# A change to a kernel

A Trainium2 kernel in raw Bass. Each change is traced through the code before it is run; then its result is given, and at the end why.

## The inputs

The reference program's inputs, by name, type and shape:

~~~text
x: float32 [6250, 256]
src: int32 [200000]
dst: int32 [200000]
edge_weight: float32 [200000]
L0_gnn_W1: float32 [256, 64]
L0_gnn_b1: float32 [64]
L0_gnn_W2: float32 [64, 32]
L0_gnn_b2: float32 [32]
L0_gnn_Wd1: float32 [32, 64]
L0_gnn_bd1: float32 [64]
L0_gnn_Wd2: float32 [64, 256]
L0_gnn_bd2: float32 [256]
L0_ffn_Wr: float32 [256, 8]
L0_ffn_W1s: float32 [256, 1024]
L0_ffn_b1s: float32 [1024]
L0_ffn_W2s: float32 [1024, 256]
L0_ffn_b2s: float32 [256]
L0_ffn_W1p: float32 [8, 256, 1024]
L0_ffn_b1p: float32 [8, 1024]
L0_ffn_W2p: float32 [8, 1024, 256]
L0_ffn_b2p: float32 [8, 256]
~~~

## The kernel

This version passes the check below. Parts that the changes do not touch are left out, as marked.

~~~python
import concourse.bass as bass
from concourse import mybir
from contextlib import ExitStack
def gnn_moe_kernel(nc, x, src, dst, ew, gw1, gb1, gw2, gb2, wd1, bd1, wd2, bd2,
                   wr, w1s, b1s, w2s, b2s, w1p, b1p, w2p, b2p, out):
    f32, i32, u32, bf16 = mybir.dt.float32, mybir.dt.int32, mybir.dt.uint32, mybir.dt.bfloat16
    ALU, ACT, AX = mybir.AluOpType, mybir.ActivationFunctionType, mybir.AxisListType
    P = 128
    N, D = x.shape
    E = src.shape[0]
    H, L = gw2.shape
    NE = wr.shape[1]
    F = w1s.shape[1]
    KD, KF = D // P, F // P
    NB = -(-N // P)
    NP = NB * P
    LASTB = N - (NB - 1) * P
    UC, UD, UQ = 8, 28, 4
    NTILE = -(-E // (P * 2 * 56)) * 112
    RB = -(-NTILE // P)
    NQ4 = NTILE // UQ
    assert NTILE % (2 * UC) == 0 and NTILE % (2 * UD) == 0
    FULL = E // P
    REST = E - FULL * P
    TS = 7
    NT = NB // TS
    assert NB == NT * TS and NE == 8
    EPS = 1e-5
# ... lines 29 to 66 stand in the diff
            rows = [c1.enter_context(nc.sbuf_tensor(f"rows{k}", [P, RB, P], f32)) for k in range(3)]
            irow = c1.enter_context(nc.sbuf_tensor("irow", [P, RB, P], i32))
            mm = c1.enter_context(nc.sbuf_tensor("mm", [P, 2, RB], f32))
            mmg = c1.enter_context(nc.sbuf_tensor("mmg", [RB, 2, P // UQ], f32))
            mmi = c1.enter_context(nc.sbuf_tensor("mmi", [RB, 2, P // UQ], i32))
            q4 = c1.enter_context(nc.sbuf_tensor("q4", [1, 2, RB * P // UQ], i32))
            q4f = c1.enter_context(nc.sbuf_tensor("q4f", [1, 2, NQ4], f32))
            nvf = c1.enter_context(nc.sbuf_tensor("nvf", [1, 4, NTILE // UC], f32))
            rest = c1.enter_context(nc.sbuf_tensor("rest", [P, NTILE], f32))
            iotai = c1.enter_context(nc.sbuf_tensor("iotai", [P, P + NB], i32))
            zer = c1.enter_context(nc.sbuf_tensor("zer", [1, NTILE // UC], f32))
            s_pad, s_src, s_dst, s_ew = sem("pad_set"), sem("src_in"), sem("dst_in"), sem("ew_in")
            s_x, s_xpad, s_conv, s_id = sem("x_in"), sem("xpad_set"), sem("rows_ready"), sem("consts_set")
            s_tp, s_ev, s_mm, s_mmt = sem("edges_transposed"), sem("edges_copied"), sem("minmax_ready"), sem("minmax_transposed")
            s_blk, s_sd, s_sl, s_ch, s_ch2, s_srcc = sem("blocks_ready"), sem("span_stored"), sem("span_loaded"), sem("vchain"), sem("pchain"), sem("src_used")
            block = c1.enter_context(nc.Block())
            RBF = FULL // P
            RR = FULL - RBF * P
            xb = x[0:(NB - 1) * P, :].rearrange("(b p) d -> p b d", p=P)
            @block.sync
            def _(sp):
                def load(dst_t, src_d, s):
                    sp.dma_start(dst_t[:, 0:RBF, :], src_d[0:RBF * P * P].rearrange("(b p j) -> p b j", p=P, j=P)).then_inc(s, 16)
                    sp.dma_start(dst_t[0:RR, RBF, :], src_d[RBF * P * P:FULL * P].rearrange("(p j) -> p j", j=P)).then_inc(s, 16)
# ... lines 91 to 94 left out
                load(rows[2], ew, s_ew)
# ... lines 96 to 98 left out
                for q in range(4):
                    a, b = q * (NB - 1) // 4, (q + 1) * (NB - 1) // 4
                    sp.dma_start(xr[:, a:b, :], xb[:, a:b, :]).then_inc(s_x, 16)
                sp.dma_start(xr[0:LASTB, NB - 1, :], x[(NB - 1) * P:N, :]).then_inc(s_x, 16)
                sp.wait_ge(s_blk, 1)
                for m in range(2):
                    sp.dma_start(span_dram[m, :].rearrange("(b k) -> b k", b=RB), mmi[:, m, :]).then_inc(s_sd, 16)
# ... lines 106 to 109 left out
            def _(pool):
                pool.memset(ident[:, :], 0.0)
                pool.memset(ones[:, :], 1.0)
                pool.memset(half[:, :], -0.5)
                pool.memset(zer[:, :], 0.0)
                pool.memset(tri[:, :], 1.0)
                pool.memset(valid[:, :], 1.0)
                pool.iota(iotai[:, 0:P], pattern=[[1, P]], base=0, channel_multiplier=0)
                pool.iota(iotai[:, P:P + NB], pattern=[[P, NB]], base=0, channel_multiplier=0).then_inc(s_ch2, 1)
                pool.wait_ge(s_ch2, 1)
                pool.affine_select(out=tri[:, :], in_=tri[:, :], compare_op=ALU.is_gt, fill=0.0,
                                   base=0, pattern=[[1, P]], channel_multiplier=-1)
                pool.affine_select(out=valid[:, :], in_=valid[:, :], compare_op=ALU.is_ge, fill=0.0,
                                   base=LASTB - 1, pattern=[[0, 1]], channel_multiplier=-1)
                pool.affine_select(out=ident[:, :], in_=ident[:, :], compare_op=ALU.not_equal, fill=1.0,
                                   base=0, pattern=[[-1, P]], channel_multiplier=1).then_inc(s_id, 1)
            @block.vector
            def _(v):
                n = [0]
                def link(ins):
                    n[0] += 1
                    ins.then_inc(s_ch, 1)
                    v.wait_ge(s_ch, n[0])
                v.memset(irow[:, RBF, :], N - 1).then_inc(s_pad, 1)
                v.memset(rows[2][:, RBF, :], 0.0).then_inc(s_pad, 1)
# ... lines 135 to 158 left out
                for tab, u in zip(spans, (UC, UD)):
                    G = NTILE // u
                    first, last, before, more = (nvf[:, k, 0:G] for k in range(4))
# ... lines 162 to 181 left out
                for t in range(NB):
                    last = v.bn_stats(stat[:, t, :], xr[:, t, :])
                link(last)
                for t in range(NB):
                    last = v.bn_aggr(mv[:, t, :], stat[:, t, :])
# ... lines 187 to 206 left out
        def edge_pass(name, C, stride, U, table, dt):
# ... lines 208 to 211 left out
            with ExitStack() as c:
                oh = [c.enter_context(nc.sbuf_tensor(f"oh{k}_{name}", [P, U, P], dt)) for k in range(3)]
                rel = c.enter_context(nc.sbuf_tensor(f"rel_{name}", [P, 3, U], f32))
                cols = c.enter_context(nc.sbuf_tensor(f"cols_{name}", [P, 2, 2, U], f32))
                if deg:
                    msg = c.enter_context(nc.sbuf_tensor(f"msg_{name}", [P, 2, U, 4], dt))
                else:
                    idx = c.enter_context(nc.sbuf_tensor(f"idx_{name}", [P, 2, U], u32))
                    msg = c.enter_context(nc.sbuf_tensor(f"msg_{name}", [P, 2, U, C], f32))
# ... lines 221 to 240 left out
                    def _(pool):
                        with nc.gpsimd.Fori(0, groups // 2) as i:
                            for s in range(2):
                                pool.wait_ge(s_idx, i * 2 + s + 1)
                                pool.sem_inc(s_turn, 1)
                                for j in range(U):
                                    pool.indirect_dma_start(out=msg[:, s, j, :], out_offset=None, in_=table,
                                                            in_offset=bass.IndirectOffsetOnAxis(ap=idx[:, s, j:j + 1], axis=0)).then_inc(s_g[s], 16)
# ... lines 249 to 330 left out
            def _(pool):
                pow_neg_half(pool, rstd[:, :], tmp[:, :]).then_inc(a, 1)
# ... lines 333 to 336 left out
            def _(v):
                v.tensor_reduce(dis[:, :], sums[:, 0:NB * 4].rearrange("p (b c) -> p b c", c=4), AX.X, ALU.add).then_inc(c_, 1)
                v.wait_ge(c_, 1)
                v.tensor_scalar(tmp[:, :], dis[:, :], 1e-12, None, ALU.max).then_inc(a, 1)
                v.wait_ge(a, 1)
                v.tensor_scalar(dis[:, :], dis[:, :], 0.0, None, ALU.is_gt).then_inc(c_, 1)
                v.wait_ge(b, 1)
                v.wait_ge(c_, 2)
                v.tensor_tensor(dis[:, :], dis[:, :], mv[:, :, 1], ALU.mult)
            @block.gpsimd
            def _(pool):
                pool.wait_ge(a, 1)
                pow_neg_half(pool, mv[:, :, 1], tmp[:, :]).then_inc(b, 1)
        pow_phase("deg", degrees)
        def normalise(block, name, s_extra=None):
            s_n, s_t, s_e = sem(f"normed_{name}"), sem(f"transposed_{name}"), sem(f"xT_{name}")
            @block.vector
            def _(v):
                with nc.vector.Fori(0, NT) as i:
                    for j in range(TS):
                        t = i * TS + j
                        v.wait_ge(s_t, t + 1)
                        v.tensor_scalar(xn[:, 0, :], xr[:, bass.ds(t, 1), :].rearrange("p a d -> p (a d)"),
                                        mv[:, bass.ds(t, 1), 0:1].rearrange("p a b -> p (a b)"),
                                        rstd[:, bass.ds(t, 1)], ALU.subtract, ALU.mult).then_inc(s_n, 1)
            @block.tensor
            def _(pe):
                pe.sem_inc(s_t, 1)
                with nc.tensor.Fori(0, NT) as i:
                    for j in range(TS):
                        t = i * TS + j
                        pe.wait_ge(s_n, t + 1)
                        pe.wait_ge(s_e, t + 1)
                        for k in range(KD):
                            last = pe.transpose(bank[0][:, k * P:(k + 1) * P], xn[:, 0, k * P:(k + 1) * P], ident[:, :])
                        last.then_inc(s_t, 1)
            @block.scalar
            def _(act):
                act.sem_inc(s_e, 1)
                with nc.scalar.Fori(0, NT) as i:
                    for j in range(TS):
                        t = i * TS + j
                        act.wait_ge(s_t, t + 2)
                        act.activation(xT[:, :, bass.ds(t * P, P)], bank[0][:, 0:KD * P].rearrange("p (k c) -> p k c", k=KD),
                                       ACT.Copy).then_inc(s_e, 1)
# ... lines 382 to 384 left out
        def make_table(name, K, pieces, lhsT_of, w_tile, C, table):
            with ExitStack() as c:
# ... lines 387 to 389 left out
                def _(pe):
                    for t in range(NB):
                        if t >= 2:
                            pe.wait_ge(s_s, t - 1)
                        for k in range(pieces):
                            last = pe.matmul(bank[t % 2][:, 0:C], lhsT_of(k, t), w_tile[0:K, k, :], start=(k == 0), stop=(k == pieces - 1))
                        last.then_inc(s_h, 1)
                @block.vector
                def _(v):
                    for t in range(NB):
                        v.wait_ge(s_h, t + 1)
                        v.tensor_scalar(acc[:, t * C:(t + 1) * C], bank[t % 2][:, 0:C], dis[:, t:t + 1], None, ALU.mult).then_inc(s_s, 1)
                @block.sync
                def _(sp):
                    sp.wait_ge(s_s, NB)
                    sp.dma_start(table.rearrange("(b p) c -> p b c", p=P), acc_of(C)).then_inc(s_d, 16)
                    sp.wait_ge(s_d, 16)
        with ExitStack() as cg:
            w1t = cg.enter_context(nc.sbuf_tensor("gw1_sb", [P, KD, H], f32))
            w2t = cg.enter_context(nc.sbuf_tensor("gw2_sb", [H, 1, L], f32))
# ... lines 410 to 414 left out
            with ExitStack() as c:
                s_w = sem("gnn_weights_in")
                block = c.enter_context(nc.Block())
                @block.sync
                def _(sp):
# ... lines 420 to 431 left out
            def finish_conv(name, C, brow):
                with ExitStack() as c:
                    s_c, s_t, s_e = sem(f"relu_{name}"), sem(f"hT_psum_{name}"), sem(f"hT_{name}")
                    block = c.enter_context(nc.Block())
                    @block.vector
                    def _(v):
                        a = acc_of(C)
                        v.tensor_tensor(a, sums[:, 0:NB * C].rearrange("p (b c) -> p b c", c=C), dis[:, :].unsqueeze(2).broadcast_to([P, NB, C]), ALU.mult).then_inc(s_c, 1)
                        v.wait_ge(s_c, 1)
                        v.tensor_tensor(a, a, brow[:, :].unsqueeze(1).broadcast_to([P, NB, C]), ALU.add).then_inc(s_c, 1)
                        v.wait_ge(s_c, 2)
                        v.tensor_scalar(a, a, 0.0, None, ALU.max).then_inc(s_c, 1)
                    @block.tensor
                    def _(pe):
                        pe.wait_ge(s_c, 3)
                        for q, t0 in enumerate(range(0, NB, 4)):
                            if q >= 2:
                                pe.wait_ge(s_e, q - 1)
                            for t in range(t0, min(t0 + 4, NB)):
                                last = pe.transpose(bank[q % 2][0:C, (t - t0) * P:(t - t0 + 1) * P], acc[:, t * C:(t + 1) * C], ident[:, :])
                            last.then_inc(s_t, 1)
                    @block.scalar
                    def _(act):
                        for q, t0 in enumerate(range(0, NB, 4)):
                            w = min(4, NB - t0) * P
                            act.wait_ge(s_t, q + 1)
                            act.activation(hT[0:C, t0 * P:t0 * P + w], bank[q % 2][0:C, 0:w], ACT.Copy).then_inc(s_e, 1)
            finish_conv("c1", H, b1row)
            make_table("g2", H, 1, lambda k, t: hT[0:H, t * P:(t + 1) * P], w2t, L, g2_dram)
            edge_pass("c2", L, L, UC, g2_dram, f32)
            finish_conv("c2", L, b2row)
            with ExitStack() as c:
                s_d, s_dr, s_y, s_sg, s_x1, s_st = sem("d_psum"), sem("d_relu"), sem("xhat_psum"), sem("sigmoid"), sem("x1"), sem("stats2")
                s_one, s_pw = sem("ones_row"), sem("rstd2")
                sg = c.enter_context(nc.sbuf_tensor("sg", [P, 2, D], f32))
                block = c.enter_context(nc.Block())
                dT = xT[:, 1, :]
                NQ = -(-NP // 512)
                @block.tensor
                def _(pe):
                    for q in range(NQ):
# ... lines 473 to 475 left out
                        pe.matmul(bank[q % 2][0:H, 0:w], wd1t[:, :], hT[0:L, q * 512:q * 512 + w], start=True, stop=True).then_inc(s_d, 1)
                    pe.wait_ge(s_one, 1)
                    pe.wait_ge(s_dr, NQ)
                    for t in range(NB):
                        if t >= 2:
                            pe.wait_ge(s_sg, t - 1)
                        pe.matmul(bank[2 + t % 2][:, 0:D], dT[0:H + 1, t * P:(t + 1) * P], wd2t[:, :], start=True, stop=True).then_inc(s_y, 1)
                @block.scalar
                def _(act):
                    for q in range(NQ):
                        w = min(512, NP - q * 512)
                        act.wait_ge(s_d, q + 1)
                        act.activation(dT[0:H, q * 512:q * 512 + w], bank[q % 2][0:H, 0:w], ACT.Relu, bias=bd1c[:, :]).then_inc(s_dr, 1)
                    for t in range(NB):
                        act.wait_ge(s_y, t + 1)
                        if t >= 2:
                            act.wait_ge(s_x1, t - 1)
                        act.activation(sg[:, t % 2, :], bank[2 + t % 2][:, 0:D], ACT.Sigmoid).then_inc(s_sg, 1)
                @block.vector
                def _(v):
                    v.memset(dT[H:H + 1, :], 1.0).then_inc(s_one, 1)
                    for t in range(NB):
                        v.wait_ge(s_sg, t + 1)
                        v.tensor_tensor(xr[:, t, :], xr[:, t, :], sg[:, t % 2, :], ALU.add).then_inc(s_x1, 1)
                    v.wait_ge(s_x1, NB)
                    for t in range(NB):
                        last = v.bn_stats(stat[:, t, :], xr[:, t, :])
                    last.then_inc(s_st, 1)
                    v.wait_ge(s_st, 1)
                    for t in range(NB):
                        last = v.bn_aggr(mv[:, t, :], stat[:, t, :])
                    last.then_inc(s_st, 1)
                    v.wait_ge(s_st, 2)
                    v.tensor_scalar(tmp[:, :], mv[:, :, 1], EPS, None, ALU.add).then_inc(s_st, 1)
                @block.gpsimd
                def _(pool):
                    pool.wait_ge(s_st, 3)
                    pow_neg_half(pool, rstd[:, :], tmp[:, :]).then_inc(s_pw, 1)
# ... lines 514 to 535 stand in the diff
                sp.dma_start(wrt[:, :, :], wr.rearrange("(k p) e -> p k e", p=P)).then_inc(s_w, 16)
                sp.dma_start(b1r[0:NE * KF, :], b1p.rearrange("e (k p) -> (e k) p", p=P)).then_inc(s_w, 16)
# ... lines 538 to 543 stand in the diff
                pe.wait_ge(s_w, 48)
                pe.transpose(bank[1][:, 0:(NE + 1) * KF], b1r[:, :], ident[0:(NE + 1) * KF, 0:(NE + 1) * KF]).then_inc(s_bt, 1)
                for t in range(NB):
# ... lines 547 to 556 stand in the diff
                def link(ins):
                    n[0] += 1
                    ins.then_inc(s_ch, 1)
                    v.wait_ge(s_ch, n[0])
                v.wait_ge(s_bt, 1)
                v.tensor_copy(b1t[:, :], bank[1][:, 0:(NE + 1) * KF])
                v.wait_ge(s_l, 1)
                link(v.tensor_copy(lg[:, :, :], bank[0][:, 0:NB * NE].rearrange("p (t e) -> p t e", e=NE)))
                for t in range(NB):
                    last = v.max(m8[:, t, :], lg[:, t, :])
                link(last)
                for t in range(NB):
                    last = v.max_index(i8[:, t, :], m8[:, t, :], lg[:, t, :])
                link(last)
                link(v.tensor_copy(i8f[:, :, :], i8[:, :, 0:2]))
                link(v.tensor_tensor(dl[:, :, 0], m8[:, :, 0], m8[:, :, 1], ALU.subtract))
# ... lines 573 to 671 stand in the diff
def kernel(**inputs):
    import numpy as _np
    import concourse.bacc as _bacc
    from concourse import mybir as _mybir
    from concourse.bass_utils import run_bass_kernel_spmd as _run
    nc = _bacc.Bacc("TRN2", target_bir_lowering=False, num_devices=1)
    arrays, args = {}, []
    for name in _INS:
        a = _np.ascontiguousarray(inputs[name])
        arrays[f"in_{name}_dram"] = a
        args.append(nc.dram_tensor(f"in_{name}_dram", a.shape, _mybir.dt.from_np(a.dtype), kind="ExternalInput").ap())
    shape = inputs['x'].shape
    args.append(nc.dram_tensor("out_0_dram", tuple(shape), _mybir.dt.float32, kind="ExternalOutput").ap())
    gnn_moe_kernel(nc, *args)
    r = _run(nc, [arrays], core_ids=[0])
    return r.results[0]["out_0_dram"]
~~~

## The check

Each version is built for the chip and then run in the instruction-level simulator with its race detector on. The run must end, and the outputs must be finite and agree with the reference within bounds. A version can fail by a data race, a semaphore race, a deadlock, NaN or inf, wrong values, a read of memory that it has not written, or a refusal by the build. The simulator fills memory that was never written with NaN and refuses most reads of bytes that still belong to an earlier tile. The race detector takes semaphore waits and drains, with what follows from them, as order. Queue order serves between TensorE's matmuls and transposes, except in the row-tile case below; on another engine it does not order a compute instruction's write after an earlier compute instruction's read, whatever the distance. It also counts as data races, when nothing orders them, two engines on one PSUM bank and 32-partition quadrant, reads included; two matmuls from different row tiles of one tiling mode into one bank and quadrant; and two Pool instructions in which different Q7 cores both read or both write the same 16 partitions, the cores being counted from each operand's start partition. A wait on an engine's compute instruction covers its earlier compute instructions. Most reads of SBUF or PSUM bytes last written under another tensor's name are refused, padding included.

## Change 1, to the kernel above

~~~diff
--- before.py
+++ after.py
@@ -29,38 +29,48 @@
     g1_dram = nc.dram_tensor("g1_table", (NP, H), f32).ap()
     g2_dram = nc.dram_tensor("g2_table", (NP, L), f32).ap()
     span_dram = nc.dram_tensor("span_scratch", (2, RB * P // UQ), i32).ap()
-    vb_dram = None
+    UT = 2 * P
+    UMAX = N * 2 // UT + NE
+    x_dram = nc.dram_tensor("expert_rows", ((UMAX + 1) * UT, D), f32).ap()
+    y_dram = nc.dram_tensor("expert_results", ((UMAX + 1) * UT, D), f32).ap()
     with ExitStack() as ctx:
+        graph = ExitStack()
         def sb(name, shape, dt=f32):
             return ctx.enter_context(nc.sbuf_tensor(name, shape, dt))
+        def sbg(name, shape, dt=f32):
+            return graph.enter_context(nc.sbuf_tensor(name, shape, dt))
         def sem(name):
             return ctx.enter_context(nc.semaphore(name))
         sums = ctx.enter_context(nc.psum_tensor("psum", [P, 8 * 512], f32))
         bank = [sums[:, i * 512:(i + 1) * 512] for i in range(8)]
         xr = sb("xr", [P, NB, D])
         xT = sb("xT", [P, KD, NP])
-        edges = sb("edges", [P, 3, RB * P])
-        iota = sb("iota", [P, P])
-        base = sb("base", [P, NB])
         tri = sb("tri", [P, P])
+        ones = sb("ones", [P, P])
+        ident = sb("ident", [P, P])
         valid = sb("valid", [P, 1])
-        acc = sb("acc", [P, NB * H])
+        mv = sb("mv", [P, NB, 2])
+        rstd = sb("rstd", [P, NB])
+        b1t = sb("b1t", [P, (NE + 1) * KF])
+        topw = sb("topw", [P, NB, 2])
+        slots = sb("slots", [P, NB, 2])
+        ends = sb("ends", [1, NE], i32)
+        edges = sbg("edges", [P, 3, RB * P])
+        iota = sbg("iota", [P, P])
+        base = sbg("base", [P, NB])
+        acc = sbg("acc", [P, NB * H])
         def acc_of(C):
             return acc[:, 0:NB * C].rearrange("p (b c) -> p b c", c=C)
-        dis = sb("dis", [P, NB])
-        stat = sb("stat", [P, NB, 6])
-        mv = sb("mv", [P, NB, 2])
-        rstd = sb("rstd", [P, NB])
-        tmp = sb("tmp", [P, NB])
-        ident = sb("ident", [P, P])
-        ones = sb("ones", [P, P])
-        half = sb("half", [P, NB])
-        spans = [sb("spans_layer", [1, 3, NTILE // UC], i32), sb("spans_degrees", [1, 3, NTILE // UD], i32)]
-        wparts = sb("wparts", [P, NTILE, 4], bf16)
-        self_h = sb("self_h", [P, NB, 4], bf16)
-        iotah = sb("iotah", [P, P], bf16)
-        identh = sb("identh", [P, P], bf16)
-        xn = sb("xn", [P, 2, D])
+        dis = sbg("dis", [P, NB])
+        stat = sbg("stat", [P, NB, 6])
+        tmp = sbg("tmp", [P, NB])
+        half = sbg("half", [P, NB])
+        spans = [sbg("spans_layer", [1, 3, NTILE // UC], i32), sbg("spans_degrees", [1, 3, NTILE // UD], i32)]
+        wparts = sbg("wparts", [P, NTILE, 4], bf16)
+        self_h = sbg("self_h", [P, NB, 4], bf16)
+        iotah = sbg("iotah", [P, P], bf16)
+        identh = sbg("identh", [P, P], bf16)
+        xn = sbg("xn", [P, 2, D])
         def pow_neg_half(pool, out_, in_):
             return nc.gpsimd.tensor_tensor(out_, in_, half[:, :], ALU.pow)
         with ExitStack() as c1:
@@ -514,22 +524,30 @@
         with ExitStack() as c:
             block = c.enter_context(nc.Block())
             normalise(block, "ln2")
-        mask = sb("mask", [P, NB, NE + 1])
-        b1t = sb("b1t", [P, (NE + 1) * KF])
+        graph.close()
         with ExitStack() as c:
-            wrt = c.enter_context(nc.sbuf_tensor("wr_sb", [P, KD, NE], f32))
-            lg = c.enter_context(nc.sbuf_tensor("lg", [P, NB, NE], f32))
-            m8 = c.enter_context(nc.sbuf_tensor("m8", [P, NB, NE], f32))
-            i8 = c.enter_context(nc.sbuf_tensor("i8", [P, NB, NE], u32))
-            i8f = c.enter_context(nc.sbuf_tensor("i8f", [P, NB, 2], f32))
-            dl = c.enter_context(nc.sbuf_tensor("dl", [P, NB, 2], f32))
-            wt = c.enter_context(nc.sbuf_tensor("wt", [P, NB, 2], f32))
-            eq = c.enter_context(nc.sbuf_tensor("eq", [P, 2, NB, NE], f32))
-            ei = c.enter_context(nc.sbuf_tensor("ei", [P, NE], i32))
-            ef = c.enter_context(nc.sbuf_tensor("ef", [P, NE], f32))
-            b1r = c.enter_context(nc.sbuf_tensor("b1r", [(NE + 1) * KF, P], f32))
-            s_bt = sem("biases_transposed")
-            s_w, s_l, s_i, s_ch, s_dl, s_wt = sem("wr_in"), sem("logits"), sem("expert_ids"), sem("routerchain"), sem("gap"), sem("topw")
+            def sbr(name, shape, dt=f32):
+                return c.enter_context(nc.sbuf_tensor(name, shape, dt))
+            wrt = sbr("wr_sb", [P, KD, NE])
+            lg = sbr("lg", [P, NB, NE])
+            m8 = sbr("m8", [P, NB, NE])
+            i8 = sbr("i8", [P, NB, NE], u32)
+            i8f = sbr("i8f", [P, NB, 2])
+            dl = sbr("dl", [P, NB, 2])
+            eq = sbr("eq", [P, 2, NB, NE])
+            both = sbr("both", [P, NB, NE])
+            slot = sbr("slot", [P, NB, NE])
+            upto = sbr("upto", [P, NE, NB])
+            prod = sbr("prod", [P, NB, NE])
+            zer = sbr("zer_row", [P, NB])
+            nu = sbr("nu", [P, NE])
+            nui = sbr("nui", [P, NE], i32)
+            uend = sbr("uend", [P, NE])
+            ei = sbr("ei", [P, NE], i32)
+            ef = sbr("ef", [P, NE])
+            b1r = sbr("b1r", [(NE + 1) * KF, P])
+            s_bt, s_both, s_cnt = sem("biases_transposed"), sem("choices"), sem("counts")
+            s_w, s_l, s_i, s_ch, s_dl, s_wt = sem("wr_in"), sem("logits"), sem("expert_ids"), sem("routerchain"), sem("gap"), sem("topw_set")
             block = c.enter_context(nc.Block())
             @block.sync
             def _(sp):
@@ -538,6 +556,7 @@
                 sp.dma_start(b1r[NE * KF:(NE + 1) * KF, :], b1s.rearrange("(k p) -> k p", p=P)).then_inc(s_w, 16)
             @block.gpsimd
             def _(pool):
+                pool.memset(zer[:, :], 0.0)
                 pool.iota(ei[:, :], pattern=[[1, NE]], base=0, channel_multiplier=0).then_inc(s_i, 1)
             @block.tensor
             def _(pe):
@@ -547,10 +566,13 @@
                     for k in range(KD):
                         last = pe.matmul(bank[0][:, t * NE:(t + 1) * NE], xT[:, k, t * P:(t + 1) * P], wrt[:, k, :], start=(k == 0), stop=(k == KD - 1))
                 last.then_inc(s_l, 1)
+                pe.wait_ge(s_both, 1)
+                pe.matmul(bank[2][:, 0:NB * NE], tri[:, :], both[:, :, :].rearrange("p b e -> p (b e)"), start=True, stop=True)
+                pe.matmul(bank[3][:, 0:NB * NE], ones[:, :], both[:, :, :].rearrange("p b e -> p (b e)"), start=True, stop=True).then_inc(s_cnt, 1)
             @block.scalar
             def _(act):
                 act.wait_ge(s_dl, 1)
-                act.activation(wt[:, :, :], dl[:, :, :], ACT.Sigmoid).then_inc(s_wt, 1)
+                act.activation(topw[:, :, :], dl[:, :, :], ACT.Sigmoid).then_inc(s_wt, 1)
             @block.vector
             def _(v):
                 n = [0]
@@ -573,99 +595,309 @@
                 v.tensor_tensor(dl[:, :, 1], m8[:, :, 1], m8[:, :, 0], ALU.subtract).then_inc(s_dl, 1)
                 v.wait_ge(s_i, 1)
                 link(v.tensor_copy(ef[:, :], ei[:, :]))
-                v.wait_ge(s_wt, 1)
                 for k in range(2):
-                    q = eq[:, k, :, :]
-                    link(v.tensor_tensor(q, ef[:, :].unsqueeze(1).broadcast_to([P, NB, NE]), i8f[:, :, k:k + 1].broadcast_to([P, NB, NE]), ALU.is_equal))
-                    link(v.tensor_tensor(q, q, wt[:, :, k:k + 1].broadcast_to([P, NB, NE]), ALU.mult))
-                link(v.tensor_tensor(mask[:, :, 0:NE], eq[:, 0, :, :], eq[:, 1, :, :], ALU.add))
-                v.memset(mask[:, :, NE:NE + 1], 1.0)
+                    last = v.tensor_tensor(eq[:, k, :, :], ef[:, :].unsqueeze(1).broadcast_to([P, NB, NE]), i8f[:, :, k:k + 1].broadcast_to([P, NB, NE]), ALU.is_equal)
+                link(last)
+                link(v.tensor_tensor(both[:, :, :], eq[:, 0, :, :], eq[:, 1, :, :], ALU.add))
+                v.tensor_scalar(both[:, NB - 1, :], both[:, NB - 1, :], valid[:, :], None, ALU.mult).then_inc(s_both, 1)
+                v.wait_ge(s_cnt, 1)
+                count = bank[3][:, 0:NB * NE].rearrange("p (b e) -> p b e", e=NE)
+                for e in range(NE):
+                    last = v.tensor_tensor_scan(upto[:, e, :], count[:, :, e], zer[:, :], 0.0, ALU.add, ALU.add)
+                link(last)
+                link(v.tensor_scalar(nu[:, :], upto[:, :, NB - 1], 1.0, float(UT - 1), ALU.max, ALU.add))
+                link(v.tensor_copy(nui[:, :], nu[:, :]))
+                link(v.tensor_scalar(nui[:, :], nui[:, :], UT.bit_length() - 1, None, ALU.arith_shift_right))
+                link(v.tensor_copy(nu[:, :], nui[:, :]))
+                link(v.tensor_tensor_scan(uend[:, :], nu[:, :], zer[:, 0:NE], 0.0, ALU.add, ALU.add))
+                link(v.tensor_copy(ends[:, :], uend[0:1, :]))
+                link(v.tensor_tensor(nu[:, :], uend[:, :], nu[:, :], ALU.subtract))
+                link(v.tensor_scalar(nu[:, :], nu[:, :], float(UT), None, ALU.mult))
+                link(v.tensor_tensor(slot[:, :, :], upto[:, :, :].rearrange("p e b -> p b e"), count, ALU.subtract))
+                link(v.tensor_tensor(slot[:, :, :], slot[:, :, :], bank[2][:, 0:NB * NE].rearrange("p (b e) -> p b e", e=NE), ALU.add))
+                link(v.tensor_tensor(slot[:, :, :], slot[:, :, :], nu[:, :].unsqueeze(1).broadcast_to([P, NB, NE]), ALU.add))
+                for k in range(2):
+                    link(v.tensor_tensor(prod[:, :, :], slot[:, :, :], eq[:, k, :, :], ALU.mult))
+                    link(v.tensor_reduce(slots[:, :, k], prod[:, :, :], AX.X, ALU.add))
+        b1_of = lambda e, f: b1t[:, e * KF + f:e * KF + f + 1]
+        hh = sb("hh", [P, KF, UT])
+        w1s_t = sb("w1s_sb", [P, KD, F])
+        w2s_t = sb("w2s_sb", [P, KF, D])
+        b2s_t = sb("b2s_sb", [P, D])
+        KH = KF // 2
+        def up(pe, w1, rows_of, half_, W):
+            for f in range(half_ * KH, (half_ + 1) * KH):
+                for k in range(KD):
+                    last = pe.matmul(bank[f // 2][:, (f % 2) * UT:(f % 2) * UT + W], w1[:, k, f * P:(f + 1) * P], rows_of(k),
+                                     start=(k == 0), stop=(k == KD - 1))
+            return last
+        def down(pe, w2, half_, W):
+            for h in range(W // P):
+                for f in range(half_ * KH, (half_ + 1) * KH):
+                    last = pe.matmul(bank[5 + h][:, 0:D], hh[:, f, h * P:(h + 1) * P], w2[:, f, :], start=(f == 0), stop=(f == KF - 1))
+            return last
+        def gelu(act, e, half_, W):
+            for f in range(half_ * KH, (half_ + 1) * KH):
+                last = act.activation(hh[:, f, 0:W], bank[f // 2][:, (f % 2) * UT:(f % 2) * UT + W], ACT.Gelu, bias=b1_of(e, f))
+            return last
+        TG = 4
+        STEPS = (NB - 1) // TG
+        PH = STEPS
+        assert NB - 1 == TG * STEPS and 2 * PH * 2 == NB - 1
+        class Shared:
+            def __init__(self, name, t0, rest):
+                self.t0, self.rest = t0, rest
+                self.s_h, self.s_gl, self.s_y, self.s_yd, self.s_b = (sem(f"{w}_{name}") for w in ("h_psum", "gelu", "y_psum", "y_added", "bias_added"))
+            def tensor(self, pe, u, t, W=UT):
+                rows = lambda k: xT[:, k, bass.ds(t * P, W)]
+                up(pe, w1s_t, rows, 0, W).then_inc(self.s_h, 1)
+                up(pe, w1s_t, rows, 1, W).then_inc(self.s_h, 1)
+                pe.wait_ge(self.s_yd, u + 1)
+                pe.wait_ge(self.s_gl, u * 2 + 1)
+                down(pe, w2s_t, 0, W)
+                pe.wait_ge(self.s_gl, u * 2 + 2)
+                down(pe, w2s_t, 1, W).then_inc(self.s_y, 1)
+            def scalar(self, act, u, W=UT):
+                for h in range(2):
+                    act.wait_ge(self.s_h, u * 2 + h + 1)
+                    gelu(act, NE, h, W).then_inc(self.s_gl, 1)
+            def vector(self, v, u, t, W=UT):
+                for h in range(W // P):
+                    o = xr[:, bass.ds(t + h, 1), :].rearrange("p a d -> p (a d)")
+                    last = v.tensor_tensor(o, o, b2s_t[:, :], ALU.add)
+                last.then_inc(self.s_b, 1)
+                v.wait_ge(self.s_b, u + 1)
+                v.wait_ge(self.s_y, u + 1)
+                for h in range(W // P):
+                    o = xr[:, bass.ds(t + h, 1), :].rearrange("p a d -> p (a d)")
+                    last = v.tensor_tensor(o, bank[5 + h][:, 0:D], o, ALU.add)
+                last.then_inc(self.s_yd, 1)
+            def tensor_program(self, pe):
+                pe.sem_inc(self.s_yd, 1)
+                with nc.tensor.Fori(0, PH) as i:
+                    self.tensor(pe, i, i * 2 + self.t0)
+                if self.rest:
+                    self.tensor(pe, PH, NB - 1, P)
+            def scalar_program(self, act):
+                with nc.scalar.Fori(0, PH) as i:
+                    self.scalar(act, i)
+                if self.rest:
+                    self.scalar(act, PH, P)
+        with ExitStack() as c:
+            xn4 = c.enter_context(nc.sbuf_tensor("xn4", [P, TG, D], f32))
+            idx = c.enter_context(nc.sbuf_tensor("slot_of", [P, TG, 2], u32))
+            zeros = c.enter_context(nc.sbuf_tensor("zeros", [P, 2, D], f32))
+            s_ws, s_zs, s_z, s_zy, s_n, s_go = sem("shared_in"), sem("zeros_set"), sem("tails_zeroed"), sem("unused_zeroed"), sem("normed"), sem("scatter_started")
+            s_sc = [sem(f"scattered{j}") for j in range(TG)]
+            sh = Shared("shared1", 0, False)
+            block = c.enter_context(nc.Block())
+            @block.sync
+            def _(sp):
+                sp.dma_start(w1s_t[:, :, :], w1s.rearrange("(k p) f -> p k f", p=P)).then_inc(s_ws, 16)
+                sp.dma_start(w2s_t[:, :, :], w2s.rearrange("(k p) d -> p k d", p=P)).then_inc(s_ws, 16)
+                sp.dma_start(b2s_t[:, :], b2s.rearrange("(o d) -> o d", o=1).broadcast_to([P, D])).then_inc(s_ws, 16)
+                sp.wait_ge(s_zs, 1)
+                for e in range(NE):
+                    end = sp.value_load(ends[0:1, e:e + 1], min_val=1, max_val=UMAX)
+                    sp.dma_start(x_dram[bass.ds((end - 1) * UT, UT), :].rearrange("(h p) d -> p h d", p=P), zeros[:, :, :]).then_inc(s_z, 16)
+                sp.dma_start(x_dram[bass.ds(end * UT, UT), :].rearrange("(h p) d -> p h d", p=P), zeros[:, :, :]).then_inc(s_z, 16)
+                with nc.sync.Fori(end, UMAX + 1) as u:
+                    sp.dma_start(y_dram[bass.ds(u * UT, UT), :].rearrange("(h p) d -> p h d", p=P), zeros[:, :, :]).then_inc(s_zy, 16)
+                sp.wait_ge(s_z, 16 * (NE + 1))
+                with nc.sync.Fori(0, end) as u:
+                    sp.sem_inc(s_zy, 16)
+                sp.wait_ge(s_zy, (UMAX + 1) * 16)
+            @block.tensor
+            def _(pe):
+                pe.wait_ge(s_ws, 48)
+                sh.tensor_program(pe)
+            @block.scalar
+            def _(act):
+                sh.scalar_program(act)
+            @block.vector
+            def _(v):
+                v.memset(zeros[:, :, :], 0.0).then_inc(s_zs, 1)
+                def prepare(i, j, t):
+                    if not isinstance(i, int) or i > 0:
+                        v.wait_ge(s_sc[j], i * 32)
+                    v.tensor_copy(idx[:, j, :], slots[:, bass.ds(t, 1), :].rearrange("p a k -> p (a k)"))
+                    v.tensor_scalar(xn4[:, j, :], xr[:, bass.ds(t, 1), :].rearrange("p a d -> p (a d)"),
+                                    mv[:, bass.ds(t, 1), 0:1].rearrange("p a b -> p (a b)"),
+                                    rstd[:, bass.ds(t, 1)], ALU.subtract, ALU.mult).then_inc(s_n, 1)
+                for j in range(TG):
+                    prepare(0, j, j)
+                with nc.vector.Fori(0, STEPS - 1) as i:
+                    for j in range(TG):
+                        prepare(i + 1, j, i * TG + TG + j)
+                    sh.vector(v, i, i * 2)
+                prepare(STEPS, 0, NB - 1)
+                sh.vector(v, STEPS - 1, STEPS * 2 - 2)
+            @block.gpsimd
+            def _(pool):
+                pool.wait_ge(s_z, 16 * (NE + 1))
+                def scatter(n, j, rows):
+                    pool.wait_ge(s_n, n + 1)
+                    pool.sem_inc(s_go, 1)
+                    for k in range(2):
+                        pool.indirect_dma_start(out=x_dram, out_offset=bass.IndirectOffsetOnAxis(ap=idx[0:rows, j, k:k + 1], axis=0),
+                                                in_=xn4[0:rows, j, :], in_offset=None).then_inc(s_sc[j], 16)
+                with nc.gpsimd.Fori(0, STEPS) as i:
+                    for j in range(TG):
+                        scatter(i * TG + j, j, P)
+                scatter(NB - 1, 0, LASTB)
+                for j in range(TG):
+                    pool.wait_ge(s_sc[j], 32 * (STEPS + (j == 0)))
         with ExitStack() as c:
             w1t = c.enter_context(nc.sbuf_tensor("w1_sb", [P, 2, KD, F], f32))
             w2t = c.enter_context(nc.sbuf_tensor("w2_sb", [P, 2, KF, D], f32))
-            b2t = c.enter_context(nc.sbuf_tensor("b2_sb", [1, NE + 1, D], f32))
-            hh = c.enter_context(nc.sbuf_tensor("hh", [P, 2, KF, P], f32))
+            b2t = c.enter_context(nc.sbuf_tensor("b2_sb", [P, 2, D], f32))
+            xin = c.enter_context(nc.sbuf_tensor("xin", [P, 2, D], f32))
+            xu = c.enter_context(nc.sbuf_tensor("xu", [P, KD, UT], f32))
+            ysb = c.enter_context(nc.sbuf_tensor("ysb", [P, 2, D], f32))
             s_w = [sem(f"expert_in{k}") for k in range(2)]
-            s_b = sem("biases_in")
-            s_h, s_gl, s_y, s_yd, s_o = sem("h_psum"), sem("gelu"), sem("y_psum"), sem("y_added"), sem("out_stored")
+            s_xin, s_t, s_xu, s_h, s_gl, s_y, s_ysb, s_st = (sem(w) for w in (
+                "unit_in", "unit_transposed", "unit_ready", "unit_h", "unit_gelu", "unit_y", "unit_result", "unit_stored"))
+            s_tok = sem("expert_done")
             block = c.enter_context(nc.Block())
-            NX = NE + 1
+            def expert_end(eng, e):
+                return eng.value_load(ends[0:1, e:e + 1], min_val=1, max_val=UMAX)
+            def unit(table, u):
+                return table[bass.ds(u * UT, UT), :].rearrange("(h p) d -> p h d", p=P)
+            @block.gpsimd
+            def _(pool):
+                for e in range(NE):
+                    if e >= 2:
+                        pool.wait_ge(s_ysb, expert_end(pool, e - 2) + 1)
+                        pool.sem_inc(s_tok, 1)
+                    pool.dma_start(w1t[:, e % 2, :, :], w1p[e].rearrange("(k p) f -> p k f", p=P)).then_inc(s_w[e % 2], 16)
+                    pool.dma_start(w2t[:, e % 2, :, :], w2p[e].rearrange("(k p) d -> p k d", p=P)).then_inc(s_w[e % 2], 16)
+                    pool.dma_start(b2t[:, e % 2, :], b2p[e].rearrange("(o d) -> o d", o=1).broadcast_to([P, D])).then_inc(s_w[e % 2], 16)
             @block.sync
             def _(sp):
-                sp.dma_start(b2t[:, 0:NE, :], b2p.rearrange("(o e) d -> o e d", o=1)).then_inc(s_b, 16)
-                sp.dma_start(b2t[:, NE, :], b2s.rearrange("(o d) -> o d", o=1)).then_inc(s_b, 16)
-                for e in range(NX):
-                    if e >= 2:
-                        sp.wait_ge(s_y, NB * (e - 1))
-                    a, b = (w1p[e], w2p[e]) if e < NE else (w1s, w2s)
-                    sp.dma_start(w1t[:, e % 2, :, :], a.rearrange("(k p) f -> p k f", p=P)).then_inc(s_w[e % 2], 16)
-                    sp.dma_start(w2t[:, e % 2, :, :], b.rearrange("(k p) d -> p k d", p=P)).then_inc(s_w[e % 2], 16)
-                sp.wait_ge(s_yd, NB * NX + 2)
-                sp.dma_start(out[0:(NB - 1) * P, :].rearrange("(b p) d -> p b d", p=P), xr[:, 0:NB - 1, :]).then_inc(s_o, 16)
-                sp.dma_start(out[(NB - 1) * P:N, :], xr[0:LASTB, NB - 1, :]).then_inc(s_o, 16)
-                sp.wait_ge(s_o, 32)
+                sp.dma_start(xin[:, :, :], unit(x_dram, 0)).then_inc(s_xin, 16)
+                total = expert_end(sp, NE - 1)
+                with nc.sync.Fori(0, total) as u:
+                    sp.wait_ge(s_t, u + 1)
+                    sp.dma_start(xin[:, :, :], unit(x_dram, u + 1)).then_inc(s_xin, 16)
+                    sp.wait_ge(s_ysb, u + 2)
+                    sp.dma_start(unit(y_dram, u), ysb[:, :, :]).then_inc(s_st, 16)
+                sp.wait_ge(s_st, total * 16 + 16)
+                sp.sem_inc(s_tok, 1)
             @block.tensor
             def _(pe):
-                pe.wait_ge(s_b, 32)
-                def up(e, n, t):
+                pe.sem_inc(s_ysb, 1)
+                def transposes(n):
+                    pe.wait_ge(s_xin, n * 16 + 16)
+                    for h in range(2):
+                        for k in range(KD):
+                            last = pe.transpose(bank[4][:, k * UT + h * P:k * UT + (h + 1) * P], xin[:, h, k * P:(k + 1) * P], ident[:, :])
+                    last.then_inc(s_t, 1)
+                transposes(0)
+                first = 0
+                for e in range(NE):
                     s = e % 2
-                    r = slot(n)
-                    pe.wait_ge(s_gl, n + 1)
-                    for f in range(KF):
-                        for k in range(KD):
-                            last = pe.matmul(bank[2 * r + f // 4][:, (f % 4) * P:(f % 4 + 1) * P], w1t[:, s, k, f * P:(f + 1) * P],
-                                             xT[:, k, bass.ds(t * P, P)], start=(k == 0), stop=(k == KD - 1))
-                    last.then_inc(s_h, 1)
-                def down(e, n):
-                    s = e % 2
-                    r = slot(n)
-                    pe.wait_ge(s_gl, n + 3)
-                    pe.wait_ge(s_yd, n + 1)
-                    for f in range(KF):
-                        pe.matmul(bank[4 + r][:, 0:D], hh[:, r, f, :], w2t[:, s, f, :], start=(f == 0), stop=False)
-                    pe.matmul(bank[4 + r][:, 0:D], ones[0:1, :], b2t[0:1, e, :], start=False, stop=True).then_inc(s_y, 1)
-                for e in range(NX):
-                    pe.wait_ge(s_w[e % 2], 32 * (e // 2 + 1))
-                    base = e * NB
-                    cur = [base % 2]
-                    slot = lambda n: cur[0]
-                    up(e, base, 0)
-                    with nc.tensor.Fori(0, (NB - 1) // 2) as i:
-                        for j in range(2):
-                            cur[0] = (base + j + 1) % 2
-                            up(e, i * 2 + (base + j + 1), i * 2 + j + 1)
-                            cur[0] = (base + j) % 2
-                            down(e, i * 2 + (base + j))
-                    cur[0] = (base + NB - 1) % 2
-                    down(e, base + NB - 1)
-            def tiles(eng, body):
-                for e in range(NX):
-                    base = e * NB
-                    with eng.Fori(0, (NB - 1) // 2) as i:
-                        for j in range(2):
-                            body(e, (base + j) % 2, i * 2 + (base + j), i * 2 + j)
-                    body(e, (base + NB - 1) % 2, base + NB - 1, NB - 1)
+                    end = expert_end(pe, e)
+                    pe.wait_ge(s_w[s], 48 * (e // 2 + 1))
+                    with nc.tensor.Fori(first, end) as u:
+                        pe.wait_ge(s_xu, u + 1)
+                        up(pe, w1t[:, s, :, :], lambda k: xu[:, k, :], 0, UT).then_inc(s_h, 1)
+                        up(pe, w1t[:, s, :, :], lambda k: xu[:, k, :], 1, UT).then_inc(s_h, 1)
+                        transposes(u + 1)
+                        pe.wait_ge(s_ysb, u + 1)
+                        pe.wait_ge(s_gl, u * 2 + 1)
+                        down(pe, w2t[:, s, :, :], 0, UT)
+                        pe.wait_ge(s_gl, u * 2 + 2)
+                        down(pe, w2t[:, s, :, :], 1, UT).then_inc(s_y, 1)
+                    first = end
             @block.scalar
             def _(act):
-                act.sem_inc(s_gl, 2)
-                def body(e, r, n, t):
-                    act.wait_ge(s_h, n + 1)
-                    if not isinstance(n, int) or n >= 2:
-                        act.wait_ge(s_yd, n + 1)
-                    for f in range(KF):
-                        last = act.activation(hh[:, r, f, :], bank[2 * r + f // 4][:, (f % 4) * P:(f % 4 + 1) * P], ACT.Gelu,
-                                              bias=b1t[:, e * KF + f:e * KF + f + 1])
-                    last.then_inc(s_gl, 1)
-                tiles(nc.scalar, body)
+                first = 0
+                for e in range(NE):
+                    end = expert_end(act, e)
+                    with nc.scalar.Fori(first, end) as u:
+                        for h in range(2):
+                            act.wait_ge(s_h, u * 2 + h + 1)
+                            gelu(act, e, h, UT).then_inc(s_gl, 1)
+                    first = end
             @block.vector
             def _(v):
-                v.sem_inc(s_yd, 2)
-                def body(e, r, n, t):
-                    v.wait_ge(s_y, n + 1)
-                    o = xr[:, bass.ds(t, 1), :].rearrange("p a d -> p (a d)")
-                    v.scalar_tensor_tensor(out=o, in0=bank[4 + r][:, 0:D], scalar=mask[:, bass.ds(t, 1), e:e + 1].rearrange("p a b -> p (a b)"),
-                                           in1=o, op0=ALU.mult, op1=ALU.add).then_inc(s_yd, 1)
-                tiles(nc.vector, body)
+                v.sem_inc(s_st, 16)
+                def take(n):
+                    v.wait_ge(s_t, n + 1)
+                    v.tensor_copy(xu[:, :, :], bank[4][:, 0:KD * UT].rearrange("p (k c) -> p k c", k=KD)).then_inc(s_xu, 1)
+                take(0)
+                first = 0
+                for e in range(NE):
+                    end = expert_end(v, e)
+                    with nc.vector.Fori(first, end) as u:
+                        take(u + 1)
+                        v.wait_ge(s_st, u * 16 + 16)
+                        v.wait_ge(s_y, u + 1)
+                        for h in range(2):
+                            last = v.tensor_tensor(ysb[:, h, :], bank[5 + h][:, 0:D], b2t[:, e % 2, :], ALU.add)
+                        last.then_inc(s_ysb, 1)
+                    first = end
+        with ExitStack() as c:
+            got = c.enter_context(nc.sbuf_tensor("got", [P, TG, 2, D], f32))
+            idx = c.enter_context(nc.sbuf_tensor("result_of", [P, TG, 2], u32))
+            s_ix, s_cm, s_go, s_sv = sem("result_slots"), sem("combined"), sem("gather_started"), sem("out_stored")
+            s_g = [sem(f"results_in{j}") for j in range(TG)]
+            sh = Shared("shared2", PH * 2, True)
+            block = c.enter_context(nc.Block())
+            @block.tensor
+            def _(pe):
+                sh.tensor_program(pe)
+            @block.scalar
+            def _(act):
+                sh.scalar_program(act)
+            @block.gpsimd
+            def _(pool):
+                def gather(n, j, rows):
+                    pool.wait_ge(s_ix, n + 1)
+                    pool.sem_inc(s_go, 1)
+                    for k in range(2):
+                        pool.indirect_dma_start(out=got[0:rows, j, k, :], out_offset=None, in_=y_dram,
+                                                in_offset=bass.IndirectOffsetOnAxis(ap=idx[0:rows, j, k:k + 1], axis=0)).then_inc(s_g[j], 16)
+                with nc.gpsimd.Fori(0, STEPS) as i:
+                    for j in range(TG):
+                        gather(i * TG + j, j, P)
+                gather(NB - 1, 0, LASTB)
+            @block.vector
+            def _(v):
+                def request(t, j):
+                    v.tensor_copy(idx[:, j, :], slots[:, bass.ds(t, 1), :].rearrange("p a k -> p (a k)")).then_inc(s_ix, 1)
+                def combine(i, j, t, rows=P, more=None):
+                    v.wait_ge(s_g[j], i * 32 + 32)
+                    o = xr[0:rows, bass.ds(t, 1), :].rearrange("p a d -> p (a d)")
+                    for k in range(2):
+                        w = topw[0:rows, bass.ds(t, 1), k:k + 1].rearrange("p a b -> p (a b)")
+                        v.scalar_tensor_tensor(out=o, in0=got[0:rows, j, k, :], scalar=w, in1=o, op0=ALU.mult, op1=ALU.add).then_inc(s_cm, 1)
+                        v.wait_ge(s_cm, t * 2 + k + 1)
+                for j in range(TG):
+                    request(j, j)
+                with nc.vector.Fori(0, STEPS - 1) as i:
+                    sh.vector(v, i, i * 2 + PH * 2)
+                    for j in range(TG):
+                        combine(i, j, i * TG + j)
+                        request(i * TG + TG + j, j)
+                sh.vector(v, STEPS - 1, STEPS * 2 - 2 + PH * 2)
+                v.wait_ge(sh.s_yd, STEPS + 1)
+                for j in range(TG):
+                    combine(STEPS - 1, j, (STEPS - 1) * TG + j)
+                    if j == 0:
+                        request(NB - 1, 0)
+                sh.vector(v, STEPS, NB - 1, P)
+                v.wait_ge(sh.s_yd, STEPS + 2)
+                combine(STEPS, 0, NB - 1, LASTB)
+            @block.sync
+            def _(sp):
+                with nc.sync.Fori(0, STEPS) as i:
+                    sp.wait_ge(s_cm, i * (2 * TG) + 2 * TG)
+                    sp.dma_start(out[bass.ds(i * (TG * P), TG * P), :].rearrange("(b p) d -> p b d", p=P),
+                                 xr[:, bass.ds(i * TG, TG), :]).then_inc(s_sv, 16)
+                sp.wait_ge(s_cm, 2 * NB)
+                sp.dma_start(out[(NB - 1) * P:N, :], xr[0:LASTB, NB - 1, :]).then_inc(s_sv, 16)
+                sp.wait_ge(s_sv, 16 * (STEPS + 1))
 _INS = ['x', 'src', 'dst', 'edge_weight', 'L0_gnn_W1', 'L0_gnn_b1', 'L0_gnn_W2', 'L0_gnn_b2', 'L0_gnn_Wd1', 'L0_gnn_bd1',
         'L0_gnn_Wd2', 'L0_gnn_bd2', 'L0_ffn_Wr', 'L0_ffn_W1s', 'L0_ffn_b1s', 'L0_ffn_W2s', 'L0_ffn_b2s', 'L0_ffn_W1p',
         'L0_ffn_b1p', 'L0_ffn_W2p', 'L0_ffn_b2p']
~~~

### Trace

**Step 1. Hunks in order.**
- Setup: `vb_dram` goes. `x_dram` and `y_dram` arrive, each (UMAX+1)·256 rows. SBUF tensors split into long-lived `sb` and graph-only `sbg`; `topw`, `slots`, `ends` are new.
- Before the router: `graph.close()` frees the `sbg` tensors and `mask` goes.
- Router block: new tensors `both`, `slot`, `upto`, `prod`, `zer`, `nu`, `nui`, `uend`; new semaphores `s_both`, `s_cnt`; a Pool memset; two matmuls into banks 2 and 3; a sigmoid into `topw`; a Vector chain for slot numbers.
- After it: `hh`, `w1s_t`, `w2s_t`, `b2s_t`, helpers `up`, `down`, `gelu` (banks 0-3 and 5-6), class `Shared`.
- Three blocks: scatter plus first shared half; routed experts over 256-row units; gather, combine, store plus second shared half.

**Step 2. Shapes.** `bank[4][:, 0:KD * UT]` and `dT = xT[:, 1, :]` give KD = 2, so D = 256. `bank[f // 2]` below bank 4 gives KF = 8. NB must be a multiple of 7 and 1 modulo 4; with NB·8 ≤ 512 that allows 21 or 49. For 49, STEPS = PH = 12. Expert-phase SBUF per partition: xr 50176 + xT 50176 + hh, w1s, w2s 24576 + b2s 1024 + expert buffers 40960 + about 3.3 KB of small tensors, near 170 KB. The SBUF page of the Trainium skill leaves about 208 KiB usable, so space is not at issue there.

**Step 3. Do freed tensors get read after `graph.close()`?** New code uses `tri`, `ones`, `ident`, `valid`, `mv`, `rstd`, `xr`, `xT`, all on `sb`. `xn`, `tmp` and `half` end with ln2 and rstd2. Nothing freed is read in the printed lines.

**Step 4. Router values.** `tri` is 1 where column > partition, so bank 2 holds the exclusive prefix and bank 3 the tile totals. `both` is complete at `s_both`, and its invalid rows are cleared by `valid`. The scan reads one PSUM input and `zer`; `zer` is set before the iota that increments `s_i`, and Vector waited for `s_i`. nu = (max(count,1)+255)>>8. The sum over experts is at most floor((2N+8+8·255)/256), which is 2N//256+8 = UMAX. Dependent chain steps go through `link`. Removing `s_wt`'s wait leaves `topw` to a later block. The operands look legal.

**Step 5. DRAM coverage.** SP zeroes unit `end_e - 1` for each expert and unit `total`. Each expert owns at least one unit, so these nine are distinct. Earlier units are completely filled. Pool waits `s_z, 16 * (NE + 1)` before scattering. y units end..UMAX are zeroed and the others stored later. The wait for (UMAX+1)·16 on `s_zy` needs every increment, so no subset can meet it. Scatters k = 0 and k = 1 go to different rows; whether the detector sees rows or the whole table is not shown.

**Step 6. First shared block, Vector's loop.** Prologue: prepare(0,0..3), no waits. Trip i = 0: prepare(1,j) waits `s_sc[j]` ≥ 32, then `sh.vector(v, 0, 0)`. Writing tiles 0 and 1 after their earlier reads: `s_sc[0..3]` ≥ 32 follows Pool's wait on `s_n`, so those reads are ordered. Middle trip i = 5: waits 192 on each, writes tiles 10 and 11. Last: prepare(12,0,48) waits 384; `s_n` reaches 49, as scatter(48) asks. These orders hold.

**Step 7. Who orders `b2s_t` before Vector's first read?** The writer is SP:
`sp.dma_start(b2s_t[:, :], ...).then_inc(s_ws, 16)`.
The reader is Vector, at the head of `Shared.vector`:
`last = v.tensor_tensor(o, o, b2s_t[:, :], ALU.add)`, followed only afterwards by `v.wait_ge(self.s_y, u + 1)`.
The one wait on `s_ws` is `pe.wait_ge(s_ws, 48)`. Its effect reaches Vector through `s_y`, which u = 0 waits for after the bias read.
Vector's waits before that read are `s_sc[0..3]` ≥ 32. These lead back to Pool's waits on `s_n` (Vector itself) and `s_z`. `s_z` counts SP's zeroing DMAs, issued after the weight loads; SP waits only `s_zs` between, which Vector's memset raises. No link passes through `s_ws`.

**Step 8. Does a later SP DMA's count carry the earlier one?** The DMA page of the Trainium skill says completion is not FIFO per issuing engine, and that the ordering an author has is the DMA's own completion semaphore. It also says each +1 lands after earlier writes of that same SDMA engine. Both transfers have a 128-partition dimension, so on silicon that could cover the load when all sixteen engines take part in both. The check, however, takes as order semaphore waits and what follows from them, and none names `s_ws` on this path. Queue order on SP is issue order only. The access stays unordered on every schedule, even when the bytes have landed in time. From u = 1 on, the earlier `s_y` wait covers it.

**Step 9. Expert block.** At u = 0, PE transposes unit 0 after `s_xin` 16. Vector copies `xu`, and PE runs up on banks 0-3. SP refills `xin` after `s_t` 1, and transposes(1) wait `s_xin` 32. Bank 4 is rewritten after `s_xu` 1; `xu` is rewritten after `s_t` 2, which follows both ups in TensorE order. `down` waits `s_ysb` u+1 and the gelu counts; the `ysb` write waits `s_st` u·16+16. At an expert boundary `u` continues. Pool reloads slot e%2 after `s_ysb` ≥ end(e−2)+1. Vector's read of `b2t` follows `s_y`, which follows PE's `s_w` wait. This contrasts with step 7. The last prefetch reads unit `total`, zeroed earlier. No cycle appears. The DMA page advises that a DMA semaphore be 0 at first use, while `v.sem_inc(s_st, 16)` precedes the first store; the thresholds count that 16.

**Step 10. Combine block.** Requests total 4+44+1 = 49, matching `gather(48)`. At i = 10, combine takes tiles 40-43, written at i = 8 and 9; `s_y` 11 follows PE's `s_yd` ≥ 11, covering i = 9. Tiles 44-47 sit behind `s_yd` ≥ 13 and tile 48 behind 14. Refilling `got` follows `s_cm` waits through `s_ix`. Output DMAs wait 8i+8 and 98. `b2s_t` here lies past a block end whose PE had waited.

**Step 11. Weighing.** Router arithmetic, unit bounds, PSUM rotation and expert handshakes close. The unclosed place is the first bias add in "shared1": a DMA write of `b2s_t` and a Vector read with no semaphore path between. It does not depend on timing for a detector based on waits. The possible whole-table view of the scatters would give the same class. The forecast is a data race on `b2s_t`.

Verdict before the run: it fails with a data race (chance of passing: 10 in 100).

### Result

The version passed the check.

## Why change 1 passed

A near version failed with a data race:

~~~text
RaceCondition: Single-core race (core 0)
READ(xr) without proper synchronization with prior op WRITE(xr) which is DVE instruction #8549, but this READ is only synchronized with DVE instructions through #8548.
Prior Instruction I-6475 : DVE TensorTensor wait:S[y_psum_shared2]>=13 out=[dt.float32@xr_set+12288:[[12544, 128], [1, 256]]] in=[dt.float32@psum_set+2560:[[4096, 128], [1, 256]], dt.float32@xr_set+12288:[[12544, 128], [1, 256]]] op=AluOpType.add  update:S[y_added_shared2]++1
[cut]
~~~

From that version to this one:

~~~diff
--- before.py
+++ after.py
@@ -882,4 +882,5 @@
                         request(i * TG + TG + j, j)
                 sh.vector(v, STEPS - 1, STEPS * 2 - 2 + PH * 2)
+                v.wait_ge(sh.s_yd, STEPS + 1)
                 for j in range(TG):
                     combine(STEPS - 1, j, (STEPS - 1) * TG + j)
@@ -887,4 +888,5 @@
                         request(NB - 1, 0)
                 sh.vector(v, STEPS, NB - 1, P)
+                v.wait_ge(sh.s_yd, STEPS + 2)
                 combine(STEPS, 0, NB - 1, LASTB)
             @block.sync
~~~

The change adds many same-engine rewrites of `xr`, and the tightest is the end of the last block. `sh.vector(v, STEPS, NB - 1, P)` writes tile 48 and `combine(STEPS, 0, NB - 1, LASTB)` reads it at once as `in1`. The near version's message names that write: `xr_set+12288` is 48·256, and the wait is `S[y_psum_shared2]>=13`. The cut part hides the reader, which is likely this combine.

Without a wait, Vector's last ordered point is the `s_b` wait, which covers the bias add just before the write. That fits "only synchronized with DVE instructions through #8548" beside write #8549. The gather's `s_g` does not help, since `request(NB - 1, 0)` precedes the write. `v.wait_ge(sh.s_yd, STEPS + 2)` asks for 14: PE's 1 plus 13 updates. The Vector page agrees that a same-engine read directly after a write is not safe by itself, and names a semaphore as one cure.

The earlier wait, `STEPS + 1`, looks redundant to this checker: `s_b` ≥ 12 covers tiles 44 and 45, and `s_cm` waits inside the combines come before tiles 46 and 47 (not run alone).

`b2s_t` is likely ordered by SP's later zeroing DMAs: `s_z`, then Pool's wait, then `s_sc`.

On a chip. No chip run of this version is shown, and a pass in the simulator leaves that open.

The trace in hindsight. Step 8 went wrong. Step 7 had traced the chain from SP's later DMAs through `s_z` and `s_sc[j]` to Vector, and step 8 dismissed it because "none names `s_ws` on this path", and called the access unordered "on every schedule". It assumed that, for the check, a DMA's completion covers only itself, and step 11 repeated this as "no semaphore path between".

The DMA page points the other way here: each increment lands after earlier writes of that SDMA engine. The `b2s_t` load and the zero stores both have 128 as their slowest dimension, so k is 16 for each. `pool.wait_ge(s_z, 16 * (NE + 1))` needs every increment, so all sixteen engines are covered. The page's "not FIFO" warning concerns a later DMA on fewer engines. Step 7's "No link passes through `s_ws`" was true but not decisive.

Step 10 did reach the real risk, placing tile 48 behind 14, though it did not say why that wait is needed. Its wait of 13 for tiles 44-47 is not the only order they have.

To carry over. When a change makes an engine read back what its immediately preceding instruction wrote, look for a wait on that write's own increment; before calling a DMA load unordered, follow waits on later DMAs of the same issuer and compare how many SDMA engines each uses.
